# A change to a kernel

A Trainium2 kernel in raw Bass. Each change is traced through the code before it is run; then its result is given, and at the end why.

## The inputs

From the reference program:

~~~python
kernel_name = 'mk_sandwich_d4_jaxref_r8_8b810b'
~~~

The reference program's inputs, by name, type and shape:

~~~text
L0_attn_x: float32 [8, 256, 128]
L0_attn_W_in: float32 [128, 416]
L0_attn_conv_k: float32 [4, 1, 160]
L0_attn_theta: float32 [1, 1, 32, 4, 8]
L0_attn_decay_slopes: float32 [28]
L0_attn_anchor_slopes: float32 [4]
L0_attn_score_scale: float32 [32]
L0_attn_W_re: float32 [4, 4]
L0_attn_W_im: float32 [4, 4]
L0_attn_norm_scale: float32 [8]
L0_attn_W_out: float32 [128, 128]
L0_ffn_w1: float32 [8, 512, 128]
L0_ffn_w2: float32 [8, 128, 256]
L0_ffn_router_w: float32 [8, 128]
L1_attn_Wqkv: float32 [384, 128]
L1_attn_bqkv: float32 [384]
L1_attn_Wout: float32 [128, 128]
L1_attn_bout: float32 [128]
L1_ffn_Wr: float32 [8, 128]
L1_ffn_W1: float32 [8, 128, 512]
L1_ffn_b1: float32 [8, 512]
L1_ffn_W2: float32 [8, 512, 128]
L1_ffn_b2: float32 [8, 128]
L2_attn_W_attn: float32 [128, 384]
L2_attn_W_proj: float32 [128, 128]
L2_ffn_ln1_weight: float32 [128]
L2_ffn_ln1_bias: float32 [128]
L2_ffn_ln2_weight: float32 [128]
L2_ffn_ln2_bias: float32 [128]
L2_ffn_qkv_weight: float32 [192, 128]
L2_ffn_proj_weight: float32 [128, 128]
L2_ffn_router_weight: float32 [128, 8]
L2_ffn_moe_w1: float32 [8, 128, 256]
L2_ffn_moe_w2: float32 [8, 256, 128]
L3_attn_Wc_down: float32 [128, 64]
L3_attn_Wq_up: float32 [64, 128]
L3_attn_Wkv_up: float32 [64, 16]
L3_attn_Wc_proj: float32 [128, 128]
L3_ffn_w_gate: float32 [16, 128]
L3_ffn_w1_e: float32 [16, 64, 128]
L3_ffn_w3_e: float32 [16, 64, 128]
L3_ffn_w2_e: float32 [16, 128, 64]
L3_ffn_w1_s: float32 [128, 128]
L3_ffn_w3_s: float32 [128, 128]
L3_ffn_w2_s: float32 [128, 128]
~~~

## The kernel

This version passes the check below. Parts that the changes do not touch are left out, as marked.

~~~python
from contextlib import ExitStack
import numpy as np
import concourse.bass as bass
from concourse import mybir
ALU = mybir.AluOpType
ACT = mybir.ActivationFunctionType
AX = mybir.AxisListType
F32 = mybir.dt.float32
BF16 = mybir.dt.bfloat16
POOL_GROUPS = 3
P = 128
NB, L = 8, 256
T = L // P
D = 128
# ... lines 15 to 17 left out
KCH, HC, NM = 32, 4, 8
KQ = 4
TAPS = 4
REP = KCH // KQ
QH = KQ * HC
CHUNKS = 4
HALF_M = NM // 2
CONV = D + KCH
# ... lines 26 to 49 left out
PACKS = {
    "const": Pack([("ident", P), ("rank8", 64), ("rank16", 256), ("rank4", 16), ("decay_pos", T * KCH), ("tri", P),
                   ("ones", P)]),
    "l0a": Pack([("wks", CONV), ("wq_re", P), ("wq_im", P), ("wout", D), ("conv", TAPS * CONV), ("norm_re", P),
                 ("norm_im", P), ("diag_re", P), ("diag_im", P), ("theta", NM * P), ("slope", KCH), ("score", KCH)]),
# ... lines 55 to 64 left out
PACKS_BF = {"cbf": Pack([("ident", P), ("mask_q", 384), ("mask_k", 384), ("before", P), ("ones", P)])}
def block_program(nc, x, packs, packs_bf, out):
    ctx = ExitStack()
    with ctx:
# ... lines 69 to 77 left out
        X = sb("X", [P, NB * T, D])
# ... lines 79 to 97 left out
        slope = sb("slope", [P, 4, KCH])
        logw, la, inv = sb("logw", [P, T * KCH]), sb("la", [P, T * KCH]), sb("inv", [P, T * KCH])
        pws = (sb("pw0", [P, T, D]), sb("pw1", [P, T, D]))
        arg, ya, yT = sb("arg", [P, T, D]), sb("ya", [P, T, D]), sb("yT", [P, L])
# ... lines 102 to 123 left out
        by_angle = lambda b: b.rearrange("p (r m a) -> p r m a", r=REP, m=HALF_M)
        over_angles = lambda b: b.rearrange("p (r a) -> p r a", r=REP).unsqueeze(2).to_broadcast([P, REP, HALF_M, QH])
# ... lines 126 to 156 left out
        PS = ctx.enter_context(nc.psum_tensor("PS", [P, 8, 512], F32))
# ... lines 158 to 161 left out
        DEN = PS[:, 6, 0:T * KCH]
# ... lines 163 to 174 left out
        a_w, a_soft, a_z, a_lg, a_p, a_red, a_trig, a_pp, a_cum, a_pr, a_sum, a_arg, a_sil, a_ty, a_yT = (
            sem("a_" + n) for n in "w soft z lg p red trig pp cum pr sum arg sil ty yT".split())
# ... lines 177 to 216 left out
        def split_keys(engine, l):
# ... lines 218 to 220 left out
            three = cur.unsqueeze(2).to_broadcast([P, T * nk, 3, HD])
# ... lines 222 to 233 left out
        def split_queries(engine, l, par):
            dst = QSs[par].rearrange("p n (s d) -> p n s d", d=HD)
            spread = lambda a, n: a.unsqueeze(2).to_broadcast([P, T * NH, n, HD])
# ... lines 237 to 250 left out
        def key_products(engine, u, n):
            t, g, ns = n // NG, n % NG, u + 1
            return engine.tensor_tensor(prod[:, n, 0:4 * ns * HD].rearrange("p (q s d) -> p q s d", q=4, s=ns),
                                        q2[:, t, g].unsqueeze(2).to_broadcast([P, 4, ns, HD]),
                                        KC[:, t, g, 0:ns].unsqueeze(1).to_broadcast([P, 4, ns, HD]), ALU.mult)
        def value_products(engine, u, n):
            t, g, ns = n // NG, n % NG, u + 1
            return engine.tensor_tensor(prod[:, n, 0:4 * HD * ns].rearrange("p (q d s) -> p q d s", q=4, s=ns),
                                        short(ex2, u)[:, 4 * n:4 * n + 4, :].unsqueeze(2).to_broadcast([P, 4, HD, ns]),
                                        VC[:, t, g, :, 0:ns].unsqueeze(1).to_broadcast([P, 4, HD, ns]), ALU.mult)
        block = ctx.enter_context(nc.Block())
        @block.sync
        def _(sp):
            xt = x.rearrange("b (t p) d -> p (b t) d", p=P)
            first = 2 * T
            sp.dma_start(X[:, 0:first, :], xt[:, 0:first, :]).then_inc(x_in, 16)
            for n in PACKS:
                sp.dma_start(W[n][:], packs[n]).then_inc(w_in[n], 16)
                if n == "l0a":
                    sp.dma_start(X[:, first:, :], xt[:, first:, :]).then_inc(x_rest, 16)
# ... lines 271 to 274 left out
            sp.dma_start(yt[:, 0:early_tiles, :], X[:, 0:early_tiles, :]).then_inc(st_out, 16)
            sp.wait_ge(x_done, 1 + tails)
            sp.dma_start(yt[:, early_tiles:, :], X[:, early_tiles:, :]).then_inc(st_out, 16)
            sp.wait_ge(st_out, 32)
        @block.gpsimd
        def _(pool):
            def rstd(stat, ready, count, mv, ve, rs):
                pool.wait_ge(stat, count)
                pool.tensor_tensor(ve[:], mv[:, :, 1], eps[:], ALU.add)
# ... lines 284 to 422 left out
        def _(act):
# ... lines 424 to 434 left out
            for l in run:
                if own_head(l):
                    head_copy(l, head0[l] + 1, plain=True)
                if l == L0_ATTN:
# ... lines 439 to 457 left out
                    def weights(u):
# ... lines 459 to 461 left out
                        act.activation(pws[u % 2][:].rearrange("p t (k h) -> p (t k) h", h=HC),
                                       la[:].unsqueeze(2).to_broadcast([P, T * KCH, HC]), ACT.Exp).then_inc(a_p, 1)
                    def gated(u):
                        act.wait_ge(a_arg, u + 1)
                        act.activation(ya[:], arg[:], ACT.Silu).then_inc(a_sil, 1)
# ... lines 467 to 490 left out
                elif l in (L1_ATTN, L3_ATTN):
# ... lines 492 to 516 left out
                    def one(i, par):
                        A, M, B, D = within(i, 0), within(i, 1), within(i, 2), within(i, -1)
# ... lines 519 to 552 left out
                elif l == L2_ATTN:
# ... lines 554 to 575 left out
                    def one(i, par):
                        A, B, D = within(i, 0), within(i, 1), within(i, -1)
# ... lines 578 to 637 left out
                else:
# ... lines 639 to 650 left out
                    with act.Fori(0, NB) as i:
                        for c in range(n_chunks):
# ... lines 653 to 665 left out
                            if l == L3_FFN and c == 0:
                                act.wait_ge(f["cn"], i + 1)
                                for t in range(T):
                                    ins = act.activation(cwx[:, t, :, :],
                                                         cwn[:, t].unsqueeze(2).to_broadcast([P, E16, F16]), ACT.Copy)
                                ins.then_inc(f["c"], 1)
                            if c == HEAD_AT[l]:
                                act.wait_ge(hd_tr, i + (head0[l] + 2))
                                act.activation(hN[:], TR, ACT.Copy).then_inc(f["hn"], 1)
                                if l == L1_FFN:
                                    act.drain()
                                    act.activation(hT[:], hN[:], ACT.Copy).then_inc(hd_hT, 1)
                            if c == EXP_AT[l]:
                                gate_exp(i + 1)
                        if l != L1_FFN:
                            act.activation(hT[:], hN[:], ACT.Copy).then_inc(hd_hT, 1)
        @block.tensor
        def _(pe):
            ident = w("const", "ident")
            identb = w("cbf", "ident")
            def head_transpose(l, i):
                pe.wait_ge(hd_h, i + (head0[l] + 2))
                for t in range(T):
                    ins = pe.transpose(TR[:, t * P:(t + 1) * P], h[:, t, :], ident)
                ins.then_inc(hd_tr, 1)
            pe.wait_ge(w_in["const"], 16)
            pe.sem_inc(x_done, 1)
            for l in run:
                if own_head(l):
                    pe.wait_ge(hd_h, head0[l] + 1)
                    if head0[l]:
                        pe.wait_ge(hd_hT, head0[l])
                    for t in range(T):
                        ins = pe.transpose(TR[:, t * P:(t + 1) * P], h[:, t, :], ident)
                    ins.then_inc(hd_tr, 1)
                if order[l] == 0 and l in AT or order[l] == 1:
                    pe.wait_ge(cbf_ready, 1)
                if order[l]:
                    pe.wait_ge(x_done, 1 + tail0[l])
                def unit_ready(i):
                    pe.wait_ge(hd_hT, i + (head0[l] + 1))
                def y_free(i):
                    pe.wait_ge(x_done, i + (tail0[l] + 1))
                if l == L0_ATTN:
                    pe.wait_ge(w_in["l0a"], 16)
                    pe.wait_ge(a_w, 1)
                    tri, ones = w("const", "tri"), w("const", "ones")
                    def convolve(u):
                        pe.wait_ge(hd_hT, u + (head0[l] + 1))
                        if u:
                            pe.wait_ge(a_red, u * CHUNKS)
                            pe.wait_ge(a_trig, (u - 1) * CHUNKS + 3)
                        for t in range(T):
                            for back in range(TAPS):
                                at = TAPS + t * P - back
                                pe.matmul(KV[:, t, :], hT_padded[:, at:at + P], wcv[:, TAPS - 1 - back, :],
                                          start=back == 0, stop=back == TAPS - 1)
                            ins = pe.matmul(PS[:, 1, t * L:(t + 1) * L], hT[:, t * P:(t + 1) * P],
                                            wab[:].rearrange("p g n -> p (g n)"), start=True, stop=True)
                        ins.then_inc(a_z, 1)
                    def cumulate(u, c):
                        n = u * CHUNKS + c
                        pe.wait_ge(a_pp, n + 1)
                        if n > 1:
                            pe.wait_ge(a_pr, n - 1)
                        for g, b in enumerate((cb, sbuf)):
                            dst = PS[:, 2 + 2 * (c % 2) + g, :]
                            if c >= 2:
                                pe.matmul(dst, ones, b[:, c - 2], start=True, stop=False)
                            ins = pe.matmul(dst, tri, b[:, c], start=c < 2, stop=True)
                        ins.then_inc(a_cum, 1)
                    def denominators(u):
                        y_free(u)
                        first, second = (pws[u % 2][:, t].rearrange("p (k h) -> p k h", h=HC)[:, :, 0] for t in range(T))
                        pe.matmul(DEN[:, 0:KCH], tri, first, start=True, stop=True)
                        pe.matmul(DEN[:, KCH:2 * KCH], ones, first, start=True, stop=False)
                        pe.matmul(DEN[:, KCH:2 * KCH], tri, second, start=False, stop=True)
                    def sums(u, c):
                        pe.wait_ge(a_pr, u * CHUNKS + (c + 1))
                        if c == 2:
# ... lines 746 to 754 stand in the diff
                        for t in range(T):
                            ins = pe.transpose(TR[:, t * P:(t + 1) * P], ya[:, t, :], ident)
                        ins.then_inc(a_ty, 1)
                    def project_out(u):
                        pe.wait_ge(a_yT, u + 1)
                        y_free(u)
                        for t in range(T):
                            ins = pe.matmul(Y[:, t, :], yT[:, t * P:(t + 1) * P], w("l0a", "wout"), start=True, stop=True)
                        ins.then_inc(y_ready, 1)
                    convolve(0)
                    for i in range(NB):
                        cumulate(i, 0)
                        if i:
                            gated_transpose(i - 1)
                            project_out(i - 1)
                        cumulate(i, 1)
                        head_transpose(l, i)
                        denominators(i)
                        sums(i, 0)
                        if i < NB - 1:
                            convolve(i + 1)
                        cumulate(i, 2)
                        sums(i, 1)
                        cumulate(i, 3)
                        sums(i, 2)
                        sums(i, 3)
                    gated_transpose(NB - 1)
                    project_out(NB - 1)
                elif l in (L1_ATTN, L3_ATTN):
                    a = AT[l]
                    name = {L1_ATTN: "l1a", L3_ATTN: "l3a"}[l]
                    causal = l == L3_ATTN
                    ntr, half, rows = COPIES[l], NH // 4, PARTS + AUG
                    def project(u, t, bank=7):
                        ins = pe.matmul(PS[:, bank, 0:3 * D], hT[:, t * P:(t + 1) * P], w(name, "wqkv"),
                                        start=True, stop=True)
                        ins.then_inc(a["qkv"], 1)
                    def project_down(u):
                        pe.matmul(PS[0:64, 7, 0:L], w(name, "down"), hT[:], start=True, stop=True).then_inc(a["lat"], 1)
                    def project_up(u):
                        pe.wait_ge(a["lats"], u + 1)
                        for t in range(T):
                            n = D + 2 * HD
                            ins = pe.matmul(PS[:, 7, t * n:(t + 1) * n], latT[:, t * P:(t + 1) * P],
                                            w(name, "up")[0:64], start=True, stop=True)
                        ins.then_inc(a["qkv"], 1)
                    def parts_transpose(src, pairs, bank=7):
                        for b, pair in enumerate(pairs):
                            for t in range(T):
                                s = t * NH + 2 * pair
                                ins = pe.transpose(PSB[:, bank, b * L + t * P:b * L + (t + 1) * P],
                                                   src[:, s:s + 2, :].rearrange("p a b -> p (a b)"), identb)
                        return ins
                    def keys_transpose(u, pairs, bank=7):
                        pe.wait_ge(a["ks"], u + 1)
                        parts_transpose(KS[:], pairs, bank).then_inc(a["tr"], 1)
                    def queries_transpose(u, pairs, par, bank=7):
                        pe.wait_ge(a["qs"], u + 1)
                        parts_transpose(QSs[par], pairs, bank).then_inc(a["tr"], 1)
                    def maxima_transpose(u, k, par):
                        pe.wait_ge(a["m"], u * 2 + (k + 1))
                        parts_transpose(QSs[par], range(k * half, (k + 1) * half)).then_inc(a["mtr"], 1)
                    def score_mask(bank, mask):
                        pe.matmul(PS[:, bank, 0:384], identb, w("cbf", mask), start=True, stop=False,
                                  skip_group_check=True)
                    def max_block(hh, t, par):
                        b, r = 2 + hh % 2, 64 * (hh % 2)
                        o = slice(0, P) if causal and t == 0 else slice(P, 384) if causal else slice(t * L, (t + 1) * L)
                        return pe.matmul(PS[:, b, o], QTs[par][r:r + PARTS, hh // 2, t * P:(t + 1) * P],
                                         KTs[par][r:r + PARTS, 0 if causal else hh // 2, 0:o.stop - o.start],
                                         start=not causal, stop=True, skip_group_check=causal)
                    def score_block(hh, t, par):
                        b, r = hh % 2, 64 * (hh % 2)
                        q0 = P if causal and t == 1 else 0
                        return pe.matmul(PS[:, b, t * L:(t + 1) * L - q0],
                                         KTs[par][r:r + rows, 0 if causal else hh // 2, t * P:(t + 1) * P],
                                         QTs[par][r:r + rows, hh // 2, q0:L],
                                         start=not causal, stop=True, skip_group_check=causal)
                    def step(i, k, par, for_maximum, u, hh, upar):
                        first = isinstance(i, int) and i == -1
# ... lines 835 to 876 left out
                    def outputs_transpose(u):
                        pe.wait_ge(a["ot"], u + 1)
                        for n in range(T * NH // HG):
                            ins = pe.transpose(PS[:, 4 + n // 4, (n % 4) * P:(n % 4 + 1) * P],
                                               OT[:, n * P:(n + 1) * P], ident)
                        ins.then_inc(a["otr"], 1)
                    def outputs_back(u):
                        pe.wait_ge(a["o"], u + 1)
                        y_free(u)
                        for t in range(T):
                            ins = pe.transpose(PS[:, 6, L + t * P:L + (t + 1) * P], osb[:, t, :], ident)
# ... lines 888 to 893 left out
                    def one(i, par):
                        A, M, B, D = within(i, 0), within(i, 1), within(i, 2), within(i, -1)
# ... lines 896 to 984 left out
                elif l == L2_ATTN:
# ... lines 986 to 1033 left out
                    def outputs_transpose(u):
                        pe.wait_ge(a["ot"], u + 1)
                        for n in range(T * NH // HG):
                            ins = pe.transpose(PS[:, 4 + n // 4, (n % 4) * P:(n % 4 + 1) * P],
                                               OT[:, n * P:(n + 1) * P], ident)
                        ins.then_inc(a["otr"], 1)
                    def outputs_back(u):
                        pe.wait_ge(a["o"], u + 1)
                        y_free(u)
                        for t in range(T):
                            ins = pe.transpose(PS[:, 6, L + t * P:L + (t + 1) * P], osb[:, t, :], ident)
# ... lines 1045 to 1051 left out
                    def one(i, par):
                        A, B, C, D = within(i, 0), within(i, 1), within(i, 2), within(i, -1)
# ... lines 1054 to 1108 left out
                elif l == L2_FFN:
# ... lines 1110 to 1114 left out
                    def inner_transpose(u):
                        pe.wait_ge(m_n1, u + 1)
                        for t in range(T):
                            ins = pe.transpose(PS[:, 1, t * P:(t + 1) * P], n1[:, t, :], ident)
# ... lines 1119 to 1125 left out
                    def short_transpose(u):
                        pe.wait_ge(m_ao, u + 1)
                        for t in range(T):
                            ins = pe.transpose(PS[:, 1, t * P:(t + 1) * P],
                                               ao[:, t * NH:(t + 1) * NH, :].rearrange("p a b -> p (a b)"), ident)
# ... lines 1131 to 1196 left out
                else:
# ... lines 1198 to 1212 left out
                    with pe.Fori(0, NB) as i:
# ... lines 1214 to 1229 left out
                        def share(c):
                            if c == 1:
                                pe.wait_ge(f["c"], i + 1)
                            for b in range(2):
                                for t in range(T):
                                    e = 2 * (2 * (c - 1) + b)
                                    ins = pe.transpose(
                                        PS[:, 4 + c % 2, b * L + t * P:b * L + (t + 1) * P],
                                        cwx[:, t, e:e + 2, :].rearrange("p e f -> p (e f)"), ident)
# ... lines 1239 to 1286 left out
        def _(dve):
# ... lines 1288 to 1308 left out
            def tail_add(l, i, src):
# ... lines 1310 to 1314 left out
                dve.tensor_tensor(X[:, bass.ds(i * T, T), :], X[:, bass.ds(i * T, T), :], tn[:], ALU.add)\
# ... lines 1316 to 1320 left out
            def gate_less_max(f, GATE, u):
                dve.wait_ge(f["gate"], u + 1)
                g8 = GATE[:, :, 0:E8]
                dve.tensor_reduce(gmx[:], g8, AX.X, ALU.max)
                dve.drain()
                dve.tensor_tensor(lg[:, :, 0:E8], g8, gmx[:].unsqueeze(2).to_broadcast([P, T, E8]),
                                  ALU.subtract).then_inc(f["ge"], 1)
            def gate_share(f, u, cw):
                e8 = ex[:, :, 0:E8]
                dve.wait_ge(f["gx"], u + 1)
                dve.tensor_reduce(gsm[:], e8, AX.X, ALU.add)
# ... lines 1332 to 1334 left out
                dve.tensor_tensor(cw[:, :, 0:E8], e8, gsm[:].unsqueeze(2).to_broadcast([P, T, E8]), ALU.mult)
# ... lines 1336 to 1339 left out
            def top_compare(p, n, lower):
                gt = gtb[:, :, 0:n * n].rearrange("p t (j i) -> p t j i", i=n)
                eq = eqb[:, :, 0:n * n].rearrange("p t (j i) -> p t j i", i=n)
                other = p.unsqueeze(2).to_broadcast([P, T, n, n])
                own = p.unsqueeze(3).to_broadcast([P, T, n, n])
                dve.tensor_tensor(eq, other, own, ALU.is_equal)
                dve.tensor_tensor(gt, other, own, ALU.is_gt)
                dve.drain()
                dve.tensor_tensor(eq, eq, lower.rearrange("p (a j i) -> p a j i", a=1, i=n).to_broadcast([P, T, n, n]),
                                  ALU.mult)
                dve.drain()
                dve.tensor_tensor(gt, gt, eq, ALU.add)
                dve.drain()
            def top_rank(p, n, k, weighted, scratch_rank):
                gt = gtb[:, :, 0:n * n].rearrange("p t (j i) -> p t j i", i=n)
                dve.tensor_reduce(scratch_rank, gt, AX.X, ALU.add)
                dve.drain()
                if weighted is not None:
                    dve.scalar_tensor_tensor(weighted, scratch_rank, float(k), p, ALU.is_lt, ALU.mult)
                    dve.drain()
            dve.wait_ge(x_in, 16)
            dve.wait_ge(consts, 1)
            dve.wait_ge(w_in["const"], 16)
            for l in run:
                if own_head(l):
                    head_stats(X, 0)
                    dve.wait_ge(hd_rstd, head0[l] + 1)
                    if head0[l]:
                        dve.wait_ge(hd_tr, head0[l])
                    for t in range(T):
                        ins = dve.tensor_scalar(h[:, t, :], X[:, t, :], hmv[:, t, 0:1], hrs[:, t:t + 1],
                                                ALU.subtract, ALU.mult)
                    ins.then_inc(hd_h, 1)
                    dve.drain()
                if order[l] == 0:
                    dve.wait_ge(x_rest, 16)
                    dve.wait_ge(wb_in, 16)
                    dve.tensor_copy(W["cbf"][:], cbf_f[:, 0:PACKS_BF["cbf"].width]).then_inc(cbf_ready, 1)
                if l == L0_ATTN:
                    dve.wait_ge(w_in["l0a"], 16)
                    dve.tensor_tensor(wcv[:], w("l0a", "wks").unsqueeze(1).to_broadcast([P, TAPS, CONV]),
                                      w("l0a", "conv").rearrange("p (j d) -> p j d", j=TAPS), ALU.mult)
                    dve.tensor_tensor(coef[:, 0, :], w("l0a", "norm_re"), w("l0a", "diag_re"), ALU.mult)
                    dve.tensor_tensor(coef[:, 1, :], w("l0a", "norm_im"), w("l0a", "diag_im"), ALU.mult)
                    dve.drain()
                    dve.tensor_tensor(wcv[:, :, D:CONV], wcv[:, :, D:CONV],
                                      w("l0a", "score").unsqueeze(1).to_broadcast([P, TAPS, KCH]), ALU.mult)
                    dve.tensor_tensor(wab[:, 0, :], w("l0a", "wq_re"), coef[:, 0, :], ALU.mult)
                    dve.tensor_tensor(wab[:, 1, :], w("l0a", "wq_im"), coef[:, 0, :], ALU.mult)
                    dve.tensor_tensor(wtmp[:, 0, :], w("l0a", "wq_im"), coef[:, 1, :], ALU.mult)
                    dve.tensor_tensor(wtmp[:, 1, :], w("l0a", "wq_re"), coef[:, 1, :], ALU.mult)
                    dve.drain()
                    dve.tensor_tensor(wab[:, 0, :], wab[:, 0, :], wtmp[:, 0, :], ALU.subtract)
                    dve.tensor_tensor(wab[:, 1, :], wab[:, 1, :], wtmp[:, 1, :], ALU.add)
                    dve.drain().then_inc(a_w, 1)
                    dve.tensor_scalar(theta, w("l0a", "theta"), float(1.0 / (2 * np.pi)), None, ALU.mult)
                    dve.wait_ge(a_soft, 1)
                    dve.tensor_tensor(slope[:, 0], slope[:, 2], slope[:, 3], ALU.add)
                    dve.drain()
                    dve.tensor_tensor(logw[:].rearrange("p (t k) -> p t k", t=T),
                                      w("const", "decay_pos").rearrange("p (t k) -> p t k", t=T),
                                      slope[:, 0].unsqueeze(1).to_broadcast([P, T, KCH]), ALU.mult)
                    dve.drain()
                    def exponents(u):
                        dve.wait_ge(a_z, u + 1)
                        lat = la[:].rearrange("p (t k) -> p t k", t=T)
                        dve.tensor_scalar(lat, KV[:, :, D:CONV], 20.0, -20.0, ALU.min, ALU.max)
                        dve.drain()
                        dve.tensor_tensor(la[:], la[:], logw[:], ALU.add).then_inc(a_lg, 1)
                    def turns(u, c):
                        t, half = c // 2, c % 2
                        dve.tensor_tensor(by_angle(cb[:, c]), over_angles(KV[:, t, 0:D]),
                                          by_angle(theta[:, half * 512:(half + 1) * 512]), ALU.mult)
                        dve.drain()
                        dve.tensor_scalar(sbuf[:, c], cb[:, c], MAGIC, MAGIC, ALU.add, ALU.subtract)
                        dve.drain()
                        dve.tensor_tensor(sbuf[:, c], sbuf[:, c], cb[:, c], ALU.subtract).then_inc(a_red, 1)
                    def products(u, c):
                        t, half, rest = c // 2, c % 2, HALF_M * QH
                        dve.wait_ge(a_cum, u * CHUNKS + (c + 1))
                        for g in range(2):
                            by_rep = lambda b: b.rearrange("p (r n) -> p r n", r=REP)
                            of = factors[t][:, (2 * g + half) * rest:(2 * g + half + 1) * rest]
                            ins = dve.tensor_tensor(by_rep(product(c, g)), by_rep(PS[:, 2 + 2 * (c % 2) + g, :]),
                                                    of.unsqueeze(1).to_broadcast([P, REP, rest]), ALU.mult)
                        ins.then_inc(a_pr, 1)
                    def inverses():
                        dve.tensor_scalar(inv[:], DEN, 1e-4, None, ALU.max)
                        dve.drain()
# ... lines 1429 to 1440 stand in the diff
                    turns(0, 1)
                    for i in range(NB):
                        turns(i, 2)
                        head_norm(X, (i + 1) % NB, i + (head0[l] + 2))
                        products(i, 0)
                        if i:
                            dve.wait_ge(y_ready, i + res0[l])
                            tail_stats(Y)
                        turns(i, 3)
                        if i:
                            tail_add(l, i - 1, Y)
                        products(i, 1)
                        products(i, 2)
                        if i < NB - 1:
                            exponents(i + 1)
                            turns(i + 1, 0)
                        products(i, 3)
                        if i < NB - 1:
                            head_stats(X, (i + 2) % NB)
                            turns(i + 1, 1)
                        inverses()
                        arguments(i)
                    dve.wait_ge(y_ready, NB + res0[l])
                    tail(l, NB - 1, Y)
                elif l in (L1_ATTN, L3_ATTN):
                    a = AT[l]
                    name = {L1_ATTN: "l1a", L3_ATTN: "l3a"}[l]
                    ntr, nk, half = COPIES[l], KEY_HEADS[l], NH // 4
                    nm = 2 if l == L1_ATTN else 3
                    result = acc if l == L1_ATTN else Y
                    def load_ready(u, par):
                        if not isinstance(u, int) or u > 0:
                            dve.wait_ge(a["qs"], u)
                            dve.wait_ge(a["ks"], u)
                        if not isinstance(u, int) or u > 1:
                            dve.wait_ge(a["va"], u - 1)
                    def load_qkv(u, t, par, bank=7):
                        dve.wait_ge(a["qkv"], u * LOADS[l] + (t + 1))
                        at = 0
                        for dst, width in ((qf[:], D), (kf[:], nk * HD), (vfs[par], nk * HD)):
                            flat = dst.rearrange("p n d -> p (n d)")
                            if l == L1_ATTN:
                                ins = dve.tensor_tensor(flat[:, t * width:(t + 1) * width], PS[:, bank, at:at + width],
                                                        w(name, "bqkv")[:, at:at + width], ALU.add)
                            else:
                                ins = dve.tensor_copy(
                                    flat[:, 0:T * width].rearrange("p (t f) -> p t f", t=T),
                                    PS[:, 7, 0:T * (D + 2 * HD)].rearrange("p (t f) -> p t f", t=T)[:, :, at:at + width])
                            at += width
                        ins.then_inc(a["ld"], 1)
                    def parts_copy(n, dst, bank):
                        dve.wait_ge(a["tr"], n + 1)
                        dve.tensor_copy(dst, PSB[:, bank, 0:dst.shape[1] * L].rearrange("p (a b) -> p a b", b=L))\
                           .then_inc(a["kq"], 1)
                    def maximum(u, hh):
                        dve.wait_ge(a["s"], u * NH + (hh + 1))
                        keys = L if l == L1_ATTN else P
                        dve.tensor_reduce(mx[:, hh, 0:nm],
                                          PS[:, 2 + hh % 2, 0:nm * keys].rearrange("p (t k) -> p t k", t=nm),
                                          AX.X, ALU.max).then_inc(a["mx"], 1)
                    def maximum_parts(k, par):
                        hs = slice(k * NH // 2, (k + 1) * NH // 2)
                        dve.drain()
                        if nm == 3:
                            dve.tensor_tensor(mx[:, hs, 1], mx[:, hs, 1], mx[:, hs, 2], ALU.max)
                            dve.drain()
                        m = mx[:, hs, 0:T].rearrange("p a t -> p t a")
                        QM = QSs[par].rearrange("p (t a) c -> p t a c", t=T)[:, :, hs]
                        dve.tensor_copy(QM[:, :, :, PARTS], m)
                        dve.drain()
                        dve.tensor_tensor(m, m, QM[:, :, :, PARTS], ALU.subtract)
                        dve.drain()
                        dve.tensor_copy(QM[:, :, :, PARTS + 1], m)
                        dve.drain()
                        dve.tensor_tensor(QM[:, :, :, PARTS + 2], m, QM[:, :, :, PARTS + 1], ALU.subtract)
                        dve.drain().then_inc(a["m"], 1)
                    def normalise(u):
                        dve.wait_ge(a["otr"], u + 1)
                        O = PS[:, 4:6, :].rearrange("p b (g t j r) -> p t (b g) j r", g=2, t=T, j=HG)
                        ov = osb[:].rearrange("p t (g j d) -> p t g j d", g=NH // HG, j=HG)
# ... lines 1521 to 1524 left out
                        for t in range(T):
                            ins = dve.tensor_tensor(ov[:, t], O[:, t, :, :, 0:HD],
                                                    rv[:, t].unsqueeze(3).to_broadcast([P, NH // HG, HG, HD]),
                                                    ALU.mult)
                        ins.then_inc(a["o"], 1)
                    def result_stats(u):
                        dve.wait_ge(y_ready, u + (res0[l] + 1))
                        if l == L1_ATTN:
                            dve.tensor_tensor(acc[:], Y, w(name, "bout").unsqueeze(1).to_broadcast([P, T, D]), ALU.add)
                            dve.drain()
                        tail_stats(result)
                    def one(i, par):
                        M, B, D_ = within(i, 1), within(i, 2), within(i, -1)
                        nxt = (i + 3) % NB
                        for k in range(NH):
                            if M:
                                maximum(i + 1, k)
                            if k == 0 and B:
                                head_stats(X, nxt)
# ... lines 1544 to 1551 left out
                            if k == 4 and B:
                                head_norm(X, nxt, i + (head0[l] + 4))
# ... lines 1554 to 1561 left out
                    head_stats(X, 1)
# ... lines 1563 to 1568 left out
                    head_norm(X, 1, head0[l] + 2)
# ... lines 1570 to 1572 left out
                elif l == L2_ATTN:
# ... lines 1574 to 1595 left out
                    def weights(u, p):
# ... lines 1597 to 1599 left out
                        dve.scalar_tensor_tensor(PG[p], PG[p], 0.01, PG[p], ALU.add, ALU.mult).then_inc(a["m"], 1)
                    def one(i, par):
                        A, B, C, D_ = within(i, 0), within(i, 1), within(i, 2), within(i, -1)
                        for p in range(NH // 2):
                            if A:
                                weights(i, p)
                            if p == 0 and B:
                                load_qkv(i + 1, 1, 1 - par)
                                head_norm(X, (i + 2) % NB, i + (head0[l] + 3))
# ... lines 1609 to 1613 left out
                            if p == 5 and C:
                                head_stats(X, (i + 3) % NB)
# ... lines 1616 to 1620 left out
                    head_stats(X, 1)
# ... lines 1622 to 1626 left out
                    head_norm(X, 1, head0[l] + 2)
                    parts_copy(1, KT[:, half:], 3)
                    parts_copy(3, QT[:, half:], 1)
                    head_stats(X, 2)
                    load_qkv(1, 0, 1)
                    iterations(dve, l, one)
                elif l == L2_FFN:
                    f, GATE = FF[l], GATES[l]
                    flat = lambda a: a.rearrange("p a b -> p (a b)")
                    def x_stats(u):
                        for t in range(T):
                            dve.bn_stats(xst[:, t, :], flat(X[:, bass.ds(u * T + t, 1), :]))
# ... lines 1639 to 1642 left out
                    def hidden_state(count, u):
                        dve.wait_ge(m_xrs, count)
                        for t in range(T):
                            dve.tensor_scalar(flat(H1[:, bass.ds(u * T + t, 1), :]), flat(X[:, bass.ds(u * T + t, 1), :]),
# ... lines 1647 to 1672 left out
                    def short_scores(u):
# ... lines 1674 to 1678 left out
                        dve.tensor_reduce(short(sc2, u).rearrange("p (n q) s -> p n (q s)", q=4),
                                          prod[:, :, 0:4 * ns * HD].rearrange("p n (c d) -> p n c d", d=HD), AX.X, ALU.add)
                        dve.drain()
                    def short_less_max(u):
                        sc = short(sc2, u)
                        dve.tensor_reduce(mx2[:], sc, AX.X, ALU.max)
                        dve.drain()
                        dve.tensor_tensor(sc, sc, mx2[:].unsqueeze(2).to_broadcast([P, T * NH, u + 1]), ALU.subtract).then_inc(m_sc, 1)
                    def short_values(u):
                        dve.wait_ge(m_ex, u + 1)
                        ns = u + 1
                        dve.tensor_reduce(sm2[:], short(ex2, u), AX.X, ALU.add)
# ... lines 1691 to 1695 left out
                        dve.tensor_reduce(ao[:].rearrange("p (n q) d -> p n (q d)", q=4),
                                          prod[:, :, 0:4 * HD * ns].rearrange("p n (c s) -> p n c s", s=ns), AX.X, ALU.add)
                        dve.drain()
                        dve.tensor_tensor(ao[:], ao[:], sm2[:].unsqueeze(2).to_broadcast([P, T * NH, HD]),
                                          ALU.mult).then_inc(m_ao, 1)
                    def short_add(u):
                        dve.wait_ge(m_y, u + 1)
                        dve.tensor_tensor(H1[:, bass.ds(u * T, T), :], H1[:, bass.ds(u * T, T), :],
                                          PS[:, 3, 0:L].rearrange("p (t d) -> p t d", t=T), ALU.add)
                        dve.drain()
                    def choose(u):
                        gate_share(f, u, cw)
                        top(cw[:, :, 0:E8], E8, 2, cw[:, :, 0:E8], rank[:, :, 0:E8], w("const", "rank8"))
                        dve.tensor_reduce(gsm[:], cw[:, :, 0:E8], AX.X, ALU.add)
                        dve.tensor_scalar(mbf[:], rank[:, :, 0:E8], 2.0, None, ALU.is_lt)
                        dve.drain()
                        dve.tensor_tensor(cum1[:], cum[:], mbf[:, 0, :], ALU.add)
                        dve.reciprocal(gsm[:], gsm[:])
                        dve.drain().then_inc(f["rk"], 1)
                        dve.tensor_tensor(cw[:, :, 0:E8], cw[:, :, 0:E8],
                                          gsm[:].unsqueeze(2).to_broadcast([P, T, E8]), ALU.mult)
                        dve.drain()
                    def within_capacity(u):
# ... lines 1719 to 1721 left out
                        dve.tensor_tensor(cum[:], cum1[:], mbf[:, 1, :], ALU.add)
                        dve.drain()
                    def combine(u, c):
                        dve.wait_ge(f["o"], u * E8 + (c + 3))
                        for t in range(T):
# ... lines 1727 to 1729 left out
                            else:
                                ins = dve.scalar_tensor_tensor(acc[:, t, :], src, cw[:, t, c:c + 1], acc[:, t, :],
                                                               ALU.mult, ALU.add)
                        ins.then_inc(f["oc"], 1)
                        dve.drain()
                    def add_hidden(u):
                        dve.tensor_tensor(acc[:], acc[:], H1[:, bass.ds(u * T, T), :], ALU.add)
# ... lines 1737 to 1786 left out
                else:
                    f, GATE = FF[l], GATES[l]
                    n_chunks = {L0_FFN: 8, L1_FFN: 2, L3_FFN: 5}[l]
                    def group_scores(u):
                        dve.wait_ge(f["gx"], u + 1)
                        dve.tensor_scalar(ex[:], ex[:], 1.0, None, ALU.add)
# ... lines 1793 to 1805 left out
                        dve.tensor_tensor(gsc[:].rearrange("p t g -> p (t g)"), hilo[:, 2, :, 0],
                                          hilo[:, 3, :, 1], ALU.add)
                        dve.drain()
                    def group_choice():
# ... lines 1810 to 1812 left out
                        dve.tensor_scalar(gsc[:], gal[:], -1.0, None, ALU.add)
                        ga = gal[:].unsqueeze(3).to_broadcast([P, T, NG, 4])
                        gb = gsc[:].unsqueeze(3).to_broadcast([P, T, NG, 4])
# ... lines 1816 to 1818 left out
                        dve.tensor_tensor(m4, m4, gb, ALU.add)
                        dve.drain()
                    def expert_shares():
                        top_rank(msk[:], E16, 4, msk[:], rank[:])
                        dve.tensor_reduce(gsm[:], msk[:], AX.X, ALU.add)
                        dve.drain()
                        dve.tensor_scalar(gsm[:], gsm[:], 1e-6, None, ALU.add)
# ... lines 1826 to 1828 left out
                        dve.tensor_tensor(cwn[:], msk[:], gsm[:].unsqueeze(2).to_broadcast([P, T, E16]),
# ... lines 1830 to 1843 left out
                    def combine(u, c):
                        dve.wait_ge(f["o"], u * n_chunks + (c + 3))
                        for t in range(T):
# ... lines 1847 to 1849 left out
                            else:
                                ins = dve.scalar_tensor_tensor(acc[:, t, :], src, cw[:, t, c:c + 1], acc[:, t, :],
                                                               ALU.mult, ALU.add)
# ... lines 1853 to 1873 left out
                    def unit(i, nxt, more):
                        def ahead():
                            if more:
                                head_stats(X, (i + 2) % NB)
                                if l != L1_FFN:
                                    gated(i + 1, 0)
                        if l == L0_FFN:
                            for c in range(1, n_chunks):
                                gated(i, c)
                                if c == 1:
                                    head_norm(X, nxt, i + (head0[l] + 2))
# ... lines 1885 to 1899 left out
                        elif l == L1_FFN:
                            head_norm(X, nxt, i + (head0[l] + 2))
                            dve.wait_ge(f["o"], i * n_chunks + (n_chunks + 2))
                            dve.tensor_tensor(acc[:], Y, w("l1f", "b2").unsqueeze(1).to_broadcast([P, T, D]), ALU.add)\
# ... lines 1904 to 1914 left out
                        else:
                            head_norm(X, nxt, i + (head0[l] + 2))
# ... lines 1917 to 1929 left out
                    head_stats(X, 1)
# ... lines 1931 to 1946 left out
def _by_rep(a, width):
    return np.moveaxis(a.reshape(a.shape[:-1] + (KQ, REP, width)), -3, -2).reshape(a.shape)
def _constants():
# ... lines 1950 to 1953 left out
    pos = _by_rep(np.where(np.arange(KCH) < KCH - HC, -(L - 1 - tokens), -tokens), 1)
    const = _pack(PACKS["const"], dict(ident=np.eye(P), rank8=lower(E8), rank16=lower(E16), rank4=lower(NG),
# ... lines 1956 to 1961 left out
    cbf = _pack(PACKS_BF["cbf"], dict(ident=np.eye(P), mask_q=mask_q, mask_k=mask_k,
                                      before=(r[:, None] < r[None, :]).astype(np.float32), ones=np.ones((P, P))))
    return const, cbf
def kernel(**inputs):
# ... lines 1966 to 1969 left out
    wq = W_in[:, D + KCH:].reshape(D, KQ, HC, NM, 2)
    conv = v["L0_attn_conv_k"][:, 0, :]
    over_q = lambda a: np.broadcast_to(a.reshape(1, 1, 1, HC), (1, NM, KQ, HC)).reshape(1, -1)
    both = lambda a: np.concatenate([_by_rep(a[:, :D], HC), _by_rep(a[:, D:D + KCH], 1)], axis=1)
    wq = wq.transpose(0, 3, 1, 2, 4).reshape(D, P, 2)
    theta = v["L0_attn_theta"].reshape(KQ, REP, HC, 2, HALF_M).transpose(3, 1, 4, 0, 2)
    norm = v["L0_attn_norm_scale"]
    heads = lambda a: np.ascontiguousarray(a.reshape(NH, 3, HD, -1).transpose(1, 0, 2, 3)).reshape(3 * D, -1)
    halves = lambda a: a.reshape(-1, 2, P, D).transpose(2, 0, 1, 3).reshape(P, -1)
    const, cbf = _constants()
    arrays = {
        "x": np.ascontiguousarray(v["L0_attn_x"]), "const": const, "cbf": cbf,
        "l0a": _pack(PACKS["l0a"], dict(
            wks=both(W_in), wq_re=wq[..., 0], wq_im=wq[..., 1], wout=_by_rep(v["L0_attn_W_out"].T, HC).T,
            conv=both(conv).reshape(1, -1), norm_re=over_q(norm[:HC]), norm_im=over_q(norm[HC:]),
# ... lines 1985 to 1988 left out
        "l0f": _pack(PACKS["l0f"], dict(
            router=v["L0_ffn_router_w"].T, w1=v["L0_ffn_w1"].transpose(2, 0, 1),
            w2=halves(v["L0_ffn_w2"].transpose(0, 2, 1)))),
# ... lines 1992 to 1998 left out
        "l2f": _pack(PACKS["l2f"], dict(
# ... lines 2000 to 2002 left out
            w1=v["L2_ffn_moe_w1"].transpose(1, 0, 2), w2=halves(v["L2_ffn_moe_w2"]))),
# ... lines 2004 to 2018 left out
~~~

## The check

Each version is built for the chip and then run in the instruction-level simulator with its race detector on. The run must end, and the outputs must be finite and agree with the reference within bounds. A version can fail by a data race, a semaphore race, a deadlock, NaN or inf, wrong values, a read of memory that it has not written, or a refusal by the build. The simulator fills memory that was never written with NaN and refuses most reads of bytes that still belong to an earlier tile.

## Change 1, to the kernel above

~~~diff
--- before.py
+++ after.py
@@ -746,9 +746,9 @@
                             pe.wait_ge(hd_hT, u + (head0[l] + 2))
                         for g in range(2):
                             of = by_angle(product(c, g))
-                            for m in range(0, HALF_M, 2):
-                                ins = pe.matmul(PS[:, 6 + c // 2, L:2 * L], ident, of[:, :, m:m + 2, :],
-                                                start=c % 2 + g + m == 0, stop=c % 2 + g + m == 2 + HALF_M - 2)
+                            for m in range(HALF_M):
+                                ins = pe.matmul(PS[:, 6 + c // 2, L:L + P], ident, of[:, :, m, :],
+                                                start=c % 2 + g + m == 0, stop=c % 2 + g + m == 2 + HALF_M - 1)
                         ins.then_inc(a_sum, 1)
                     def gated_transpose(u):
                         pe.wait_ge(a_sil, u + 1)
@@ -1429,12 +1429,10 @@
                         dve.reciprocal(inv[:], inv[:])
                     def arguments(u):
                         dve.wait_ge(a_sum, u * CHUNKS + CHUNKS)
-                        halves = PS[:, 6:8, L:2 * L].rearrange("p t (r m a) -> p t r a m", r=REP, m=2)
-                        dve.tensor_reduce(arg[:].rearrange("p t (r a) -> p t r a", r=REP), halves, AX.X, ALU.add)
-                        dve.drain()
-                        by_key = arg[:].rearrange("p t (k h) -> p (t k) h", h=HC)
-                        dve.tensor_tensor(by_key, by_key, inv[:].unsqueeze(2).to_broadcast([P, T * KCH, HC]), ALU.mult)\
-                           .then_inc(a_arg, 1)
+                        by_key = lambda b: b.rearrange("p t (k h) -> p t k h", h=HC)
+                        dve.tensor_tensor(by_key(arg[:]), by_key(PS[:, 6:8, L:L + P]),
+                                          inv[:].rearrange("p (t k) -> p t k", t=T).unsqueeze(3)
+                                          .to_broadcast([P, T, KCH, HC]), ALU.mult).then_inc(a_arg, 1)
                     head_stats(X, 1)
                     exponents(0)
                     turns(0, 0)
~~~

### Trace

1. Hunks in order.
 - Hunk 1, PE `sums(u, c)`: the `m` loop goes from steps of 2 (slices `m:m + 2`) to single steps (slice `m`). The output goes from `PS[:, 6 + c // 2, L:2 * L]` to `L:L + P`, banks 6 and 7. The `stop` constant goes from `2 + HALF_M - 2` to `2 + HALF_M - 1`. `a_sum` stays.
 - Hunk 2, DVE `arguments(u)`: the `tensor_reduce` from PSUM into `arg` and the `dve.drain()` go. One `tensor_tensor` multiplies PSUM banks 6 and 7, columns 256:384, by `inv` into `arg`, then increments `a_arg`.

2. Shapes of the matmul. `HALF_M` = 4, `REP` = 32/4 = 8, `QH` = 4*4 = 16. `by_angle(product(c, g))` is [128, 8, 4, 16], so `of[:, :, m, :]` is [128, 8, 16], 128 columns. The output `L:L + P` is 256:384, also 128 columns, 512 bytes, inside one bank. The old form had 8*2*16 = 256 columns, likewise a multi-dim operand against a flat output. The shapes agree.

3. Do the flags still open and close one group per bank? Start needs `c % 2 + g + m == 0`. For c = 0 that is only g = 0, m = 0, and for c = 2 likewise, so bank 6 opens at c = 0 and bank 7 at c = 2. Stop needs the sum to be 5. At c % 2 = 0 the largest sum is 0+1+3 = 4, so there is none; at c % 2 = 1 only g = 1, m = 3 gives 5. Each group is 2 chunks * 2 * 4 = 16 matmuls, one start and one stop. The old maximum was 1+1+2 = 4 against 4, which also matches.

4. Do `DEN` and the sums disturb each other in bank 6? The Trainium skill's PSUM page says a start matmul clears bits over the whole bank for the written quadrants, not data. `denominators(i)` finishes its second group (`start=True, stop=False`, then `start=False, stop=True`) before `sums(i, 0)` on the same queue, and matmuls complete in program order. Between `sums(i, 0)` and `sums(i, 1)` come `convolve(i + 1)` and `cumulate(i, 2)`. The latter writes banks 2 and 3; the bank of `KV` is not printed, but that order is untouched by the diff.

5. Values. The old pair of halves (even m and odd m) was summed by the reduce over `m`. The new matmuls add all four angles in PSUM, over both g and both chunks of a token tile. Column r*16 + a is the order that `arg` had as `(r a)`, and reading it as `(k h)` with h = 4 gives k = r*4 + q, 32 keys. `inv` as `(t k)` is [128, 2, 32], broadcast to [128, 2, 32, 4]. All three operands are [128, 2, 32, 4]. The arithmetic is the same up to rounding.

6. Legality of the new `tensor_tensor`. Only one tensor input is in PSUM; `inv` is in SBUF, and the output `arg` is in SBUF. The limit of one PSUM input for VectorE holds. PSUM access patterns have three free dims with strides 512, 4, 1. This closes.

7. Does PE overwrite banks 6 or 7 while DVE reads them? `arguments(u)` waits for `a_sum` at `u * CHUNKS + CHUNKS`: 4 for u = 0, 16 for u = 3, 32 for u = 7. All sums of unit u are then done. A later write into bank 6 is `denominators(u + 1)`, which does `y_free(u + 1)`, that is, `x_done` at u + 2 + `tail0`. With the one increment PE gives at the start, that needs the tail of unit u, which DVE issues in trip u + 1 after `arguments(u)`, with drains of `turns(u + 1, 2)` in between. Before that, `gated_transpose(u)` waits for `a_sil` at u + 1, which ACT raises only after `a_arg`. No conflict.

8. Is `arg` overwritten while ACT still reads it? In trip i the wait on `y_ready` for `i + res0[l]` follows `project_out(i - 1)`, which follows `a_yT`, behind `gated_transpose(i - 1)` and its `a_sil`. So the Silu of unit i - 1 has read `arg` before `arguments(i)` writes. The `a_arg` increment sits on the only writer.

9. The removed drain. What did it cover? It ordered the reduce into `arg` before the multiply; that pair has gone. It stood also between another writer and the multiply, however: trip i ends with `inverses()` and then `arguments(i)`. `inverses()` does `dve.tensor_scalar(inv[:], DEN, ...)`, `dve.drain()`, and as its last line `dve.reciprocal(inv[:], inv[:])`; the next line is `def arguments(u)`. Nothing drains after the reciprocal.

10. Trip 0 before the change: reciprocal writes `inv`; wait `a_sum` >= 4; reduce into `arg`; drain; multiply reads `inv`. The drain placed the reciprocal before the multiply. After the change: reciprocal writes `inv`; wait `a_sum` >= 4; multiply reads `inv`. No drain and no engine instruction stands between them.

11. Does the wait on `a_sum` order it? Its increments come from PE at the end of `sums`, which wait on `a_pr`, raised by `products`. `products(i, 3)` precedes the reciprocal on DVE, so `a_sum` can reach 4 without the reciprocal being complete. The wait is handled by the sequencer and says nothing of the reciprocal's writes.

12. Does DVE queue order suffice? The Trainium skill's VectorE page says a read after a write on the same engine without a semaphore or an intervening op can be read stale, the pipeline flush between ops not being a visibility fence. The kernel itself drains at every printed pair of this kind: `exponents` before `logw`, each step of `turns`, and within `inverses` itself. The `inv` read-after-write is unordered at every trip, 0 to 7, the first at i = 0.

13. Forecast. Flags, shapes, PSUM legality and `arg` reuse hold. The one fault is the unordered write of `inv` by the reciprocal and its read by the new multiply, certain in program structure on each trip, so the race detector should report it at the first unit. Values would only be the consequence of it. A data race is the expected first failure.

Verdict before the run: it fails with a data race (chance of passing: 5 in 100).

### Result

The version failed with a data race.

~~~text
RaceCondition: Single-core race (core 0)
READ(inv) without proper synchronization with prior op WRITE(inv) which is DVE instruction #62, but this READ is only synchronized with DVE instructions through #61.
Prior Instruction I-8871 : DVE Reciprocal out=[dt.float32@inv_set:[[64, 128], [1, 64]]] in=[dt.float32@inv_set:[[64, 128], [1, 64]]] 
Current Instruction I-8873 : DVE TensorTensor wait:S[a_sum]>=4 out=[dt.float32@arg_set:[[256, 128], [1, 256]]] in=[dt.float32@PS_set+3328:[[4096, 128], [512, 2], [1, 128]], dt.float32@inv_set:[[64, 128], [1, 64], [0, 4]]] op=AluOpType.mult  update:S[a_arg]++1
~~~

## Trying a fix

Steps 9 to 12 found this fault. The message's READ(inv) is I-8873, the new multiply with `S[a_arg]++1`; WRITE(inv), DVE instruction #62, is I-8871, the closing reciprocal of `inverses()`. The multiply is synchronized only through #61. A `dve.drain()` before the multiply supplies the order.

~~~diff
--- before.py
+++ after.py
@@ -1429,4 +1429,5 @@
                         dve.reciprocal(inv[:], inv[:])
                     def arguments(u):
+                        dve.drain()
                         dve.wait_ge(a_sum, u * CHUNKS + CHUNKS)
                         by_key = lambda b: b.rearrange("p t (k h) -> p t k h", h=HC)
~~~

The drain stands after the reciprocal and before the multiply in every trip, so `inv` is complete when it is read. It changes no semaphore count and no buffer, and DVE waits only for its own earlier instructions, so no deadlock follows. The remaining risk is a second fault that the race hid, such as the new PSUM groups or their values; steps 3, 5 and 7 hold on those, which leaves it small. Chance of passing: 93 in 100.

The patched version passed the check.

The run confirms that the drain orders the reciprocal before the multiply and that no second fault was hidden behind the race; it was not made on a chip. The patch cures the fault and keeps both hunks, which were tested together, not alone. It gives up only the change's removal of a drain from `arguments`: the function drains once again, now before its wait on `a_sum` instead of between the reduce and the multiply. A drain between that wait and the multiply would also do.

## Why change 1 failed

The deciding rule stands on the Trainium skill's VectorE page: the pipeline flush after each op does not make a same-engine read after write safe. Before the change the `tensor_reduce`, which does not read `inv`, and its `dve.drain()` stood between the reciprocal and the multiply. The page measures stale reads on trn2 for consecutive ops without a semaphore. A chip could therefore read the old `inv` whenever `a_sum` is already satisfied; no chip run of this kernel is shown.

The trace in hindsight. The forecast was right. Steps 9 to 11 decided it, and the race showed in trip 0, in line with step 13's first unit. Step 4 left the bank of `KV` open, as it is not printed, and rested on the unchanged order there. The patched version, which keeps both changed hunks, passed, which settles the doubts of steps 3 to 8 (group flags, values, PSUM operands, reuse of `arg`) for the simulator only.

To carry over. When a drain on DVE is removed, alone or together with the instruction before it, list every earlier DVE write that the drain also ordered, and check that each later reader still has a drain or a wait that covers that write.
